# A change to a kernel

A Trainium2 kernel in raw Bass. Each change is traced through the code before it is run; then its result is given, and at the end why.

## The inputs

The reference program's inputs, by name, type and shape:

~~~text
x: float32 [4, 256, 256]
ctx_512: float32 [4, 64, 64]
g_xattn: float32 [4]
g_ffn: float32 [4]
L0_xattn_Wq: float32 [2048, 256]
L0_xattn_w_kc_q: float32 [16, 128, 192]
L0_xattn_w_kc_kv: float32 [16, 128, 64]
L0_xattn_W_qr: float32 [16, 192, 64]
L0_xattn_W_kr: float32 [16, 64, 64]
L0_xattn_Wo: float32 [256, 2048]
L0_ffn_gate_w: float32 [16, 256]
L0_ffn_gate_b: float32 [16]
L0_ffn_w1: float32 [16, 176, 256]
L0_ffn_b1: float32 [16, 176]
L0_ffn_w2: float32 [16, 256, 176]
L0_ffn_b2: float32 [16, 256]
L0_ffn_w3: float32 [16, 176, 256]
L0_ffn_b3: float32 [16, 176]
L0_ffn_ws1: float32 [352, 256]
L0_ffn_bs1: float32 [352]
L0_ffn_ws2: float32 [256, 352]
L0_ffn_bs2: float32 [256]
L0_ffn_ws3: float32 [352, 256]
L0_ffn_bs3: float32 [352]
L1_xattn_Wq: float32 [2048, 256]
L1_xattn_w_kc_q: float32 [16, 128, 192]
L1_xattn_w_kc_kv: float32 [16, 128, 64]
L1_xattn_W_qr: float32 [16, 192, 64]
L1_xattn_W_kr: float32 [16, 64, 64]
L1_xattn_Wo: float32 [256, 2048]
L1_ffn_w1: float32 [1024, 256]
L1_ffn_b1: float32 [1024]
L1_ffn_w2: float32 [256, 1024]
L1_ffn_b2: float32 [256]
L2_xattn_Wq: float32 [256, 256]
L2_xattn_Wkv_expand: float32 [512, 64]
L2_xattn_Wout: float32 [256, 256]
L2_ffn_weight: float32 [256, 256]
L2_ffn_bias: float32 [256]
L3_xattn_Wq: float32 [256, 256]
L3_xattn_Wkv_expand: float32 [512, 64]
L3_xattn_Wout: float32 [256, 256]
L3_ffn_gate_w: float32 [256, 8]
L3_ffn_w_gate_up: float32 [8, 256, 1024]
L3_ffn_w_down: float32 [8, 512, 256]
L3_ffn_shared_gate_up: float32 [256, 1024]
L3_ffn_shared_down: float32 [512, 256]
~~~

## The kernel

This version passes the check below. Parts that the changes do not touch are left out, as marked.

~~~python
from contextlib import ExitStack
import numpy as np
import concourse.bass as bass
from concourse import mybir
P = 128
F32 = mybir.dt.float32
F32R = mybir.dt.float32r
BF16 = mybir.dt.bfloat16
I32 = mybir.dt.int32
ALU = mybir.AluOpType
ACT = mybir.ActivationFunctionType
AX = mybir.AxisListType.X
B, S, D = 4, 256, 256
L, DC = 64, 64
T = B * S // P
TB = S // P
KD = D // P
H = 16
NP = H // 2
HALF = B * S // 2
MAGIC = 12582912.0
MASKED = -2.0 ** 127
E3, TOP3, HID3 = 8, 2, 512
# ... lines 24 to 39 left out
PAIR_END = O_WO + 2 * D
# ... lines 41 to 47 left out
F_END = F_WO + 2 * D
VW = 34
class Count:
    def __init__(self, sem):
        self.sem, self.n, self.grow = sem, 0, None
# ... lines 53 to 56 left out
    def wait(self, eng, n=None):
# ... lines 58 to 65 left out
def mm3(pe, out, a, b, first=True, last=True):
    pe.matmul(out, a[0], b[0], start=first, stop=False)
    pe.matmul(out, a[0], b[1], start=False, stop=False)
    return pe.matmul(out, a[1], b[0], start=False, stop=last)
def program(nc, A, out, DR):
    with ExitStack() as top:
        phase = [""]
        def sbuf(ctx, name, shape, dt=F32):
            return ctx.enter_context(nc.sbuf_tensor(phase[0] + name, shape, dt))
        def kept(ctx, name, shape, dt=F32):
            return ctx.enter_context(nc.sbuf_tensor(phase[0] + name, shape, dt, side="right"))
        def split(ctx, name, shape):
            return sbuf(ctx, name + "_hi", shape, F32R), sbuf(ctx, name + "_lo", shape, F32R)
        def psum(ctx, name, shape, dt=F32):
            return ctx.enter_context(nc.psum_tensor(phase[0] + name, shape, dt))
        used = []
        def sem(ctx, name):
            used.append(nc.alloc_semaphore(phase[0] + name))
            return used[-1]
# ... lines 85 to 128 left out
        def norm(ctx, tag, banks, rooted=0, normalised=0):
# ... lines 130 to 135 left out
            def half(j):
                return slice(j // 2 * HALF, j // 2 * HALF + HALF)
# ... lines 138 to 171 left out
        def latent_rope(Y, AT):
            with ExitStack() as ctx:
# ... lines 174 to 199 left out
                FOLDED = TR[:, :, :].rearrange("p a n -> p (a n)")[:, 0:3 * B * L]
# ... lines 201 to 209 left out
                def half(j):
                    return slice(j // 2 * HALF, j // 2 * HALF + HALF)
                SECTIONS = (slice(O_WQ, O_KR), slice(O_KR, O_CK), slice(O_CK, PAIR_END))
                w_in = sem(ctx, "w_in")
# ... lines 214 to 640 left out
                    def _(act):
                        for n in range(B * ROUNDS):
                            b, r = divmod(n, ROUNDS)
                            act.wait_ge(z_ps, n + 1)
                            if b >= 2:
                                act.wait_ge(out_ps, TB * (b - 1))
                            act.activation(Z[0][:, b % 2, 2 * r * D:2 * (r + 1) * D], ZP[:, n % 4, :], ACT.Copy).then_inc(z_hi, 1)
                        early_root(act, measured, rooted)
# ... lines 649 to 711 left out
                    def _(pool):
                        pool.memset(AF[:, :, :, :].rearrange("p a j n -> p (a j n)"), 0.0).then_inc(padded, 1)
                        pool.tensor_tensor(KVF[:, :], KV[0][0:DC, :].bitcast(F32), KV[1][0:DC, :].bitcast(F32), ALU.add).then_inc(kv_whole, 1)
                        for i in range(scattered, TILES0):
                            scatter(pool, i)
                        for t in range(T):
                            pool.wait_ge(taken[t // (T // 2)], 32)
                            pool.tensor_tensor(XN[:, t, :], SUM[:, t, :], XN[:, t, :], ALU.add).then_inc(whole, 1)
# ... lines 720 to 815 left out
        def attend(tag, GS, values, gate, scale, causal, ahead, WT, ASUM):
            with ExitStack() as ctx:
# ... lines 818 to 842 left out
                with nc.Block() as block:
                    if ahead:
                        @block.sync
                        def _(sp):
                            fetch_ahead(sp, ahead, fetched)
# ... lines 848 to 925 left out
                    def _(pool):
                        for t in range(T):
                            pool.wait_ge(ssum, 2 * t + 2)
                            if t >= 2:
                                pool.wait_ge(turned, t - 1)
                            pool.tensor_tensor(wide(PROB[:, t % 2, :]), wide(DIFF[:, t % 2, :]), SM[:, t % 2, 2, :].unsqueeze(2).broadcast_to((P, H, L)), ALU.mult).then_inc(normed, 1)
                    @block.vector
                    def _(dve):
                        def z_low(n):
                            b, r = divmod(n, ROUNDS)
                            at = slice(2 * r * D, 2 * (r + 1) * D)
# ... lines 937 to 957 left out
                        for i in range(T + 2):
# ... lines 959 to 967 left out
                            if 1 <= i <= T:
                                at = (i - 1) % 2
                                dve.wait_ge(at_hi, i)
                                dve.tensor_tensor(AT[1][:, at, :], flat(TR), AT[0][:, at, :].bitcast(F32), ALU.subtract).then_inc(at_lo, 1)
# ... lines 972 to 978 stand in the diff
                KB = split(ctx, "KB", [P, B, 2, 512])
                QT = split(ctx, "QT", [P, 2, B * S])
# ... lines 981 to 1010 left out
                def spread(dst, src):
                    return (dst.rearrange("p (h l) -> p h l", h=8), src.bitcast(F32).unsqueeze(1).broadcast_to((P, 8, L)),
                            MASKH[:, :].unsqueeze(2).broadcast_to((P, 8, L)), ALU.mult)
                def keys_at(b, j):
                    return slice(j * B * L + b * L, j * B * L + (b + 1) * L)
                with nc.Block() as block:
                    if following:
                        @block.sync
                        def _(sp):
                            next_weights["load"](sp)
# ... lines 1021 to 1026 stand in the diff
                        for j in range(2):
                            c = 2 * B * L + j * P
                            last = mm3(pe, TR[:, 0, j * B * L:(j + 1) * B * L].rearrange("p (b l) -> p b l", b=B), (CWS[0][:, c:c + P], CWS[1][:, c:c + P]), latent)
                        last.then_inc(kv_ps, 1)
                        for b in range(B):
                            twice = [part[:, 2 * b * L:2 * (b + 1) * L] for part in CWS]
                            c = 2 * B * L + D
                            last = mm3(pe, VBANK[b // 2][:, (b % 2) * D:(b % 2 + 1) * D], twice, (CWS[0][:, c:c + D], CWS[1][:, c:c + D]))
# ... lines 1035 to 1037 left out
                        for u in range(4):
                            half, j = divmod(u, 2)
                            pe.wait_ge(nrm["ready"], 2 * (half + 1))
# ... lines 1041 to 1111 left out
                    def _(act):
# ... lines 1113 to 1124 left out
                        for u in range(4):
                            half, j = divmod(u, 2)
                            act.wait_ge(q_ps, u + 1)
                            act.activation(QT[0][:, j, half * HALF:(half + 1) * HALF], QBANK[u], ACT.Copy).then_inc(q_hi, 1)
                        for i in range(STEPS):
# ... lines 1130 to 1135 left out
                            if 2 <= i:
# ... lines 1137 to 1140 left out
                                act.activation(CTS[:, t % 2, :], OP[:, 0:D], ACT.Copy).then_inc(ct_out, 1)
# ... lines 1142 to 1147 left out
                    def _(pool):
# ... lines 1149 to 1154 left out
                        if following:
                            pool.wait_ge(fetched, 32)
                            pool.wait_ge(kv_ps, 3)
                            pool.tensor_copy(CWS[0][:, :], CW[:, :]).then_inc(w_split, 1)
                            pool.wait_ge(w_split, 1)
                            pool.tensor_tensor(CWS[1][:, :], CW[:, :], CWS[0][:, :].bitcast(F32), ALU.subtract).then_inc(w_split, 1)
                            pool.wait_ge(q_ps, 4)
# ... lines 1162 to 1167 stand in the diff
                        dve.wait_ge(k_hi, 1)
                        dve.tensor_tensor(KL[:, :], TR[:, 0, :], KH[:, :].bitcast(F32), ALU.subtract).then_inc(k_lo, 1)
# ... lines 1170 to 1175 left out
                        for u in range(4):
                            half, j = divmod(u, 2)
                            at = slice(half * HALF, (half + 1) * HALF)
                            dve.wait_ge(q_hi, u + 1)
                            dve.tensor_tensor(QT[1][:, j, at], QBANK[u], QT[0][:, j, at].bitcast(F32), ALU.subtract).then_inc(q_lo, 1)
                        def shift(t):
# ... lines 1182 to 1186 left out
                            dve.tensor_tensor(wide(E[:, t % 4, :]), wide(scores(t)), SM[:, t % 2, 0, :].unsqueeze(2).broadcast_to((P, H, L)), ALU.subtract).then_inc(shifted, 1)
# ... lines 1188 to 1212 left out
        def ternary(gate, WT, ASUM, ahead, split_ahead):
            NF = 8
            with ExitStack() as ctx:
# ... lines 1216 to 1221 left out
                HF = sbuf(ctx, "HF", [P, 2, HALF])
                HS = split(ctx, "HS", [P, NF, B * S])
                UP = psum(ctx, "UP", [P, 4, 512])
                NB = psum(ctx, "NB", [P, 4, 512])
# ... lines 1226 to 1228 left out
                CW, QO, CWS, WQ, VB = split_ahead
# ... lines 1230 to 1233 left out
                up_done, gelu_done, h_hi, h_lo = (sem(ctx, s) for s in ("up_done", "gelu_done", "h_hi", "h_lo"))
                down_done, added, stats = sem(ctx, "down_done"), sem(ctx, "added"), sem(ctx, "stats")
                measured, rooted = sem(ctx, "measured"), sem(ctx, "first_roots")
                CHUNKS = [(half, f) for half in range(2) for f in range(NF)]
# ... lines 1238 to 1240 left out
                with nc.Block() as block:
                    @block.sync
                    def _(sp):
                        sp.dma_start(B1[:, :], A["f1_b1"]).then_inc(b_in, 16)
                        sp.dma_start(B2[:, :], A["f1_b2"]).then_inc(b_in, 16)
                        fetch_ahead(sp, ahead, fetched)
# ... lines 1247 to 1326 left out
                    def _(pe):
# ... lines 1328 to 1331 left out
                        def up(n):
                            half, f = CHUNKS[n]
# ... lines 1334 to 1343 left out
                            last.then_inc(up_done, 1)
                        def down(t):
# ... lines 1346 to 1355 left out
                            last.then_inc(down_done, 1)
                        for n in range(FIRST):
                            up(n)
                        for t in range(T):
                            down(t)
                            for n in range(FIRST + 2 * t, min(FIRST + 2 * t + 2, 2 * NF)):
                                up(n)
                        keep_busy(pe, UP[:, 0, :], 14)
        def rounded(dve, count, dst, tmp, src, inv):
            count.inc(dve.tensor_scalar(tmp, src, inv, MAGIC, ALU.mult, ALU.add))
            count.wait(dve)
# ... lines 1367 to 1372 stand in the diff
            WQ = sbuf(ctx, "WQ8", [P, KD, D], BF16)
            WM = sbuf(ctx, "WM", [P, 4, KD])
            WMH = sbuf(ctx, "WMH", [P, KD], F32R)
            WML = sbuf(ctx, "WML", [P, KD])
            IDENTR = sbuf(ctx, "IDENTR", [P, P], F32R)
            WSC = split(ctx, "WSC", [P, KD, P])
            BI = sbuf(ctx, "BI", [P, D])
            BIG = sbuf(ctx, "BIG", [P, D])
            loaded, wst = sem(ctx, "int8_loaded"), Count(sem(ctx, "int8_weight_steps"))
            def load(sp):
                sp.dma_start(WF[:, :, :], A["f2_w"].rearrange("(k p) d -> p k d", p=P)).then_inc(loaded, 16)
                sp.dma_start(BI[:, :], A["f2_bias"]).then_inc(loaded, 16)
                sp.wait_ge(loaded, 32)
            def greatest(dve):
                dve.wait_ge(loaded, 32)
# ... lines 1388 to 1408 left out
        def int8(gate, ahead, prepared):
            WQ, IDENTR, WSC, BIG = prepared
            with ExitStack() as ctx:
# ... lines 1412 to 1432 left out
                with nc.Block() as block:
                    @block.sync
                    def _(sp):
                        fetch_ahead(sp, ahead, fetched)
                    @block.gpsimd
                    def _(pool):
                        pool.wait_ge(x_ready, 2)
                        pool.tensor_tensor(X[:, 4:8, :], X[:, 4:8, :], BIG[:, :].unsqueeze(1).broadcast_to((P, 4, D)), ALU.add).then_inc(bias_added, 1)
                        for t in range(T):
                            pool.wait_ge(ysteps, t + 1)
                            if t == 0:
                                pool.wait_ge(bias_first, 1)
                            if t == 4:
                                pool.wait_ge(bias_added, 1)
                            pool.tensor_tensor(X[:, t, :], X[:, t, :], YS[:, t % 4, :], ALU.add).then_inc(added, 1)
                    @block.scalar
                    def _(act):
                        nrm["deviation"](act)
                        act.wait_ge(wt_ps, 1)
                        act.activation(WQT[:, :, :].rearrange("p k o -> p (k o)"), WP[:, :], ACT.Copy).then_inc(wt_ready, 1)
                        for h in range(2):
                            act.wait_ge(xt_ps, h + 1)
                            act.activation(XQT[:, :, h * HALF:(h + 1) * HALF], TP[:, h, :].rearrange("p (k n) -> p k n", k=KD), ACT.Copy).then_inc(xt_sb, 1)
                        early_root(act, measured, rooted)
# ... lines 1457 to 1493 left out
                    def _(pe):
# ... lines 1495 to 1513 left out
                        for t in range(T):
# ... lines 1515 to 1518 left out
                                last = pe.matmul(OP[:, t % 4, 0:D], XQT[:, k, t * P:(t + 1) * P], WQT[:, k, :], start=k == 0, stop=k == KD - 1)
# ... lines 1520 to 1531 stand in the diff
                HF = sbuf(ctx, "HF", [P, HID3])
                HT = sbuf(ctx, "HT", [P, 2, HID3])
                XB = sbuf(ctx, "XB", [P, NB, ROW])
                XTB = sbuf(ctx, "XTB", [P, 2, D])
# ... lines 1536 to 1545 left out
                CMP = sbuf(ctx, "CMP", [P, 2, T * E * E])
# ... lines 1547 to 1556 left out
                EI = sbuf(ctx, "EI", [P, NT], I32)
                GU = psum(ctx, "GU", [P, 2, 512])
                DN = psum(ctx, "DN", [P, 2, 512])
                HP = psum(ctx, "HP", [P, 512])
# ... lines 1561 to 1566 stand in the diff
                steps = Count(sem(ctx, "norm_steps"))
                logits_ps, r_shift, r_exp = sem(ctx, "logits_in_psum"), sem(ctx, "router_shifted"), sem(ctx, "router_exp")
                route = Count(sem(ctx, "router_steps"))
                tri_ready, chosen, counted = sem(ctx, "tri_ready"), sem(ctx, "chosen"), sem(ctx, "counted")
                slots_ready, weights_ready, experts_ready = sem(ctx, "slots_ready"), sem(ctx, "weights_ready"), sem(ctx, "experts_ready")
                ids_set, copied = sem(ctx, "ids_set"), sem(ctx, "rows_copied")
                scattered, rows_in = sem(ctx, "scattered"), [sem(ctx, f"rows_in_{j}") for j in range(NB)]
                up_done, silu_done, h_full, h_turned, h_out = (sem(ctx, s) for s in ("up_done", "silu_done", "h_full", "h_turned", "h_out"))
                x_turned, x_out, down_done = sem(ctx, "x_turned"), sem(ctx, "x_out"), sem(ctx, "down_done")
                shared_added, y_ready = sem(ctx, "shared_added"), sem(ctx, "y_ready")
                stored, summed = sem(ctx, "stored"), sem(ctx, "summed")
                NBANK = (GU[:, 0, :], GU[:, 1, :], DN[:, 0, :], DN[:, 1, :])
                ITEMS = T + NT
# ... lines 1580 to 1585 stand in the diff
                    @block.sync
                    def _(sp):
                        sp.dma_start(RW[:, :, :], A["f3_router"]).then_inc(small_in, 16)
                        sp.dma_start(BEFORE[:, :], A["before8"]).then_inc(small_in, 16)
# ... lines 1590 to 1599 stand in the diff
                            sp.dma_start(XB[:, i % NB, :], DR["rows3"][i * P:(i + 1) * P, :]).then_inc(rows_in[i % NB], 16)
                            if i == NB - 1:
                                sp.wait_ge(shared_added, T)
# ... lines 1603 to 1605 left out
                    def _(pool):
                        pool.memset(ONEB[:, :], 1.0).then_inc(tri_ready, 1)
                        pool.memset(CHOSEN[:, :, :].rearrange("p t e -> p (t e)"), 0.0).then_inc(tri_ready, 1)
                        pool.wait_ge(ids_in, 16)
# ... lines 1610 to 1615 stand in the diff
                        pool.wait_ge(slots_ready, 1)
                        for k in range(2):
                            for t in range(T):
                                pool.indirect_dma_start(DR["rows3"][:, :], bass.IndirectOffsetOnAxis(ap=SLOT[:, k, t:t + 1], axis=0),
                                                        XE[:, k, t, :], None).then_inc(scattered, 16)
                        pool.wait_ge(stored, 16)
                        for i in range(NT):
# ... lines 1623 to 1625 left out
                            pool.indirect_dma_start(out[:, :], bass.IndirectOffsetOnAxis(ap=XB[:, i % NB, D:D + 1].bitcast(I32), axis=0),
                                                    YB[:, i % 3, :], None, bounds_check=B * S - 1, oob_is_err=False, compute_op=ALU.add).then_inc(summed, 16)
                        pool.wait_ge(summed, 16 * NT)
# ... lines 1629 to 1654 stand in the diff
                            tiles = slice(T // 2 * h, T // 2 * (h + 1))
                            if h == 1:
# ... lines 1657 to 1659 left out
                            for t in range(T // 2 * h, T // 2 * (h + 1)):
                                dve.tensor_scalar(XE[:, 0, t, 0:D], X[:, t, :], MOM[:, t, 0:1], RSTD[:, t:t + 1],
                                                  ALU.subtract, ALU.mult).then_inc(xn_ready, 1)
                        for j in (1, 3):
                            dve.wait_ge(xt_turned, j + 1)
                            dve.tensor_copy(XTF[:, 1, half(j)], NBANK[j]).then_inc(xt_b, 1)
# ... lines 1666 to 1672 left out
                        dve.tensor_tensor(PR[:, 0, :, :], LOG, row(0), ALU.subtract).then_inc(r_shift, 1)
# ... lines 1674 to 1685 left out
                        def rank():
                            eq2 = CMP[:, 1, :].rearrange("p (t n) -> p t n", t=T)
                            did(dve.tensor_tensor(eq2, eq2, BEFORE[:, :].unsqueeze(1).broadcast_to((P, T, E * E)), ALU.mult))
                            did(dve.tensor_tensor(CMP[:, 0, :], CMP[:, 0, :], CMP[:, 1, :], ALU.add))
                            did(dve.tensor_reduce(PR[:, 1, :, :].rearrange("p t e -> p (t e)"), CMP[:, 0, :].rearrange("p (n j) -> p n j", j=E), AX, ALU.add))
                            dve.wait_ge(tri_ready, 3)
                            dve.tensor_scalar(CHOSEN[:, 0:T, :], PR[:, 1, :, :], float(TOP3), None, ALU.is_lt).then_inc(chosen, 1)
                        def weigh():
                            did(dve.scalar_tensor_tensor(out=PR[:, 3, :, :], in0=PR[:, 1, :, :], scalar=float(TOP3), in1=PR[:, 2, :, :], op0=ALU.is_lt, op1=ALU.mult))
                            did(dve.tensor_reduce(SM[:, 3, :], PR[:, 3, :, :], AX, ALU.add))
                            did(dve.reciprocal(SM[:, 4, :], SM[:, 3, :]))
                            did(dve.tensor_tensor(PR[:, 3, :, :], PR[:, 3, :, :], row(4), ALU.mult))
                            did(dve.tensor_scalar(PR[:, 3, :, :], PR[:, 3, :, :], GATE[:, gate:gate + 1], None, ALU.mult))
                            for k in range(2):
                                route.inc(dve.scalar_tensor_tensor(out=WEIGHTS[:, k, :, :], in0=PR[:, 1, :, :], scalar=float(k), in1=PR[:, 3, :, :], op0=ALU.is_equal, op1=ALU.mult))
                            route.wait(dve)
                            dve.tensor_reduce(XE[:, :, :, D + 1:D + 2].rearrange("p k t o -> p k (t o)"), WEIGHTS[:, :, :, :], AX, ALU.add).then_inc(weights_ready, 1)
                        def place():
# ... lines 1704 to 1706 left out
                            did(dve.tensor_scalar(TE[:, 2, :], TE[:, 1, :], MAGIC, None, ALU.subtract))
# ... lines 1708 to 1715 left out
                        def owners():
                            did(dve.tensor_tensor(TE[:, 3, :], TE[:, 0, :], TE[:, 2, :], ALU.add))
# ... lines 1718 to 1727 stand in the diff
                            if n >= T + 2:
                                dve.wait_ge(up_done, n - 1)
                            dve.tensor_copy(XTB[:, n % 2, :], XP[:, 0:D]).then_inc(x_out, 1)
                        def finish(n):
                            dve.wait_ge(down_done, n + 1)
                            src = DN[:, n % 2, 0:D]
                            if n < T:
                                dve.scalar_tensor_tensor(out=X[:, n, :], in0=src, scalar=GATE[:, gate:gate + 1], in1=X[:, n, :], op0=ALU.mult, op1=ALU.add).then_inc(shared_added, 1)
                            else:
                                i = n - T
# ... lines 1738 to 1752 stand in the diff
                        for j in range(4):
                            pe.wait_ge(xn_ready, T // 2 * (j // 2 + 1))
                            for q in range(T // 2):
                                t = j // 2 * (T // 2) + q
                                last = pe.transpose(NBANK[j][:, q * P:(q + 1) * P], XE[:, 0, t, (j % 2) * P:(j % 2 + 1) * P], IDENT[:, :])
                            last.then_inc(xt_turned, 1)
                        pe.wait_ge(small_in, 16 * SMALL)
                        for t in range(T):
                            if t % (T // 2) == 0:
                                pe.wait_ge(xt_a, t // (T // 2) + 1)
                                pe.wait_ge(xt_b, t // (T // 2) + 1)
                            for k in range(KD):
                                last = pe.matmul(LG[:, t * E:(t + 1) * E], XTF[:, k, t * P:(t + 1) * P], RW[:, k, :], start=k == 0, stop=k == KD - 1)
# ... lines 1766 to 1773 stand in the diff
                            pe.matmul(PF[:, 0:(T + 1) * E], TRI[:, :], CHOSEN[:, :, :].rearrange("p t e -> p (t e)"), start=True, stop=False, skip_group_check=True)
# ... lines 1775 to 1828 stand in the diff
        def routed_many(gate, STAGE, MARKED, YB, IDX, stage_in):
            E, NT, NB, NY, HID, ROW = E0, TILES0, 12, 23, HID0, ROW0
            IN_STAGE = 55
            EARLY, EVERY = 3, 8
            ORDER = [("shared", t) for t in range(EARLY)]
# ... lines 1834 to 1837 left out
            ITEMS = len(ORDER)
            AT_TILE = [n for n, (kind, _) in enumerate(ORDER) if kind == "tile"]
            WS = STAGE[:, 0:SHARED0]
            XTF = STAGE[:, F_END:F_END + KD * B * S].rearrange("p (k n) -> p k n", k=KD)
            OHA = MARKED[:, :].bitcast(BF16).rearrange("p (t q e) -> p t q e", t=5, e=E)
            XB = MARKED[:, 0:NB * ROW].rearrange("p (i n) -> p i n", i=NB)
            def result(i):
                place = i % NY
# ... lines 1846 to 1855 left out
            with ExitStack() as ctx:
                W = sbuf(ctx, "W", [P, E, WIDTH0])
# ... lines 1858 to 1861 left out
                XTB = sbuf(ctx, "XTB", [P, 2, D])
                GB = sbuf(ctx, "GB", [P, 2, 2 * HID])
                HG = sbuf(ctx, "HG", [P, 2, 2 * HID])
                HF = sbuf(ctx, "HF", [P, 2, HID + 1])
                HFS = sbuf(ctx, "HFS", [P, 2, 2 * HID + 1])
                HT = sbuf(ctx, "HT", [P, 2, 3 * P])
# ... lines 1868 to 1883 left out
                CW = sbuf(ctx, "WEIGHT", [P, T, E])
# ... lines 1885 to 1915 left out
                up_done, biased, silu_done, h_full, h_turned, h_out = (sem(ctx, s) for s in ("up_done", "biased", "silu_done", "h_full", "h_turned", "h_out"))
                x_turned, x_out, down_done = sem(ctx, "x_turned"), sem(ctx, "x_out"), sem(ctx, "down_done")
                shared_added, y_ready = sem(ctx, "shared_added"), sem(ctx, "y_ready")
# ... lines 1919 to 1925 left out
                def half(j):
                    return slice(j // 2 * HALF, j // 2 * HALF + HALF)
# ... lines 1928 to 2010 left out
                        def silu(n):
                            kind, i = ORDER[n]
                            if kind == "shared":
                                act.wait_ge(up_done, n + 1)
                            else:
                                act.wait_ge(biased, i + 1)
                            if n >= 2:
                                act.wait_ge(h_full, n - 1)
                            src = GU[:, 0, 0:2 * HID] if kind == "shared" else GB[:, n % 2, 0:HID]
                            act.activation(HG[:, n % 2, 0:hidden(n)], src, ACT.Silu).then_inc(silu_done, 1)
# ... lines 2021 to 2160 left out
                        def x_copy(i):
                            dve.wait_ge(x_turned, i + 1)
                            if i >= 2:
                                dve.wait_ge(up_done, AT_TILE[i - 2] + 1)
                            dve.tensor_copy(XTB[:, i % 2, :], XP[:, 0:D]).then_inc(x_out, 1)
                        def finish(n, t):
                            dve.wait_ge(down_done, n + 1)
                            dve.scalar_tensor_tensor(out=X[:, t, :], in0=DN[:, n % 2, 0:D], scalar=GATE[:, gate:gate + 1], in1=X[:, t, :], op0=ALU.mult, op1=ALU.add).then_inc(shared_added, 1)
# ... lines 2169 to 2210 left out
                        def count():
                            keep_busy(pe, RL[:, :], 7)
                            pe.wait_ge(chosen, 1)
                            pe.matmul(RA[:, 0:(T + 1) * E], TRI[:, :], CHOSEN[:, :, :].rearrange("p t e -> p (t e)"), start=True, stop=False, skip_group_check=True)
                            for t in range(T):
                                last = pe.matmul(PLACE[:, t + 1:T + 1, :], ONEB[:, :], CHOSEN[:, t, :].unsqueeze(1).broadcast_to((P, T - t, E)), start=False, stop=t == T - 1, skip_group_check=True)
                            last.then_inc(counted, 1)
# ... lines 2218 to 2253 left out
                        def turn_x(i):
                            pe.wait_ge(rows_in[i % NB], 16 * (i // NB + 1))
                            if i > 0:
                                pe.wait_ge(x_out, i)
                            for k in range(KD):
                                last = pe.transpose(XP[:, k * P:(k + 1) * P], XB[:, i % NB, k * P:(k + 1) * P], IDENT[:, :])
                            last.then_inc(x_turned, 1)
# ... lines 2261 to 2318 left out
        with ExitStack() as ctx:
            phase[0] = "attn0_"
            turned_input(ctx)
            Y = split(ctx, "Y", [P, NP * D])
            AT = split(ctx, "AT", [P, NP * B * S])
# ... lines 2324 to 2327 left out
        phase[0] = "ffn0_"
# ... lines 2329 to 2334 stand in the diff
            stage_in = sem(top, "stage_in")
            phase[0] = "ffn0_"
            pending = routed_many(4, STAGE, MARKED, YB, IDX, stage_in)
            leftover = results.pop_all()
        with ExitStack() as mid:
            CW = sbuf(mid, "CW", [DC, 2 * B * L + 2 * D])
            QO = sbuf(mid, "QO", [P, 4, D])
            HM = sbuf(mid, "HEADMASK", [P, 8])
            ASUM = sbuf(mid, "ASUM", [P, 4])
            with ExitStack() as layer1:
# ... lines 2345 to 2347 left out
                with ExitStack() as ctx:
# ... lines 2349 to 2354 left out
                    def latent_values(b, pair):
                        at = slice(pair * D, (pair + 1) * D)
                        return (KVB[0][:, b, :], KVB[1][:, b, :]), (Y[0][:, at], Y[1][:, at])
                    phase[0] = "attn1_"
                    attend("a1", GS, latent_values, 1, 1.0, False, [(WT, A["f1_w"])], WT, ASUM)
                phase[0] = "kept23_"
                CWS = kept(mid, "CWS_hi", [DC, 2 * B * L + 2 * D], F32R), kept(mid, "CWS_lo", [DC, 2 * B * L + 2 * D], F32R)
                WQ = kept(mid, "WQ_hi", [P, 2, D], F32R), kept(mid, "WQ_lo", [P, 2, D], F32R)
                VB = kept(mid, "VB", [P, B, NP, VW])
                phase[0] = "ffn1_"
                ternary(5, WT, ASUM, [(CW[:, :], A["a2_cw"]), (HM[:, :], A["headmask"]), (QO[:, :, :], A["a2_qo"])], (CW, QO, CWS, WQ, VB))
            clear_semaphores()
            phase[0] = "layer23_"
# ... lines 2368 to 2381 stand in the diff
    return np.repeat(np.sin(f), 2, axis=-1).astype(np.float32), np.repeat(np.cos(f), 2, axis=-1).astype(np.float32)
def mixed_rows(a):
    a = a[list(CHANNELS)].reshape(3, 2, 1, 32, -1)
    return np.repeat(a, 2, 2).reshape(3, P, -1).transpose(1, 0, 2)
def constants():
    sin, cos = rope_table(L, DC)
    sin = np.concatenate([-sin[:, :DC // 2], sin[:, DC // 2:]], axis=1)
    qsin, qcos = rope_table(S, CQ)
# ... lines 2390 to 2435 left out
def expert_weights(a):
    def up(g, u):
        return np.concatenate([g.T.reshape(KD, P, -1), u.T.reshape(KD, P, -1)], 2).transpose(1, 0, 2).reshape(P, -1)
# ... lines 2439 to 2492 left out
~~~

## The check

Each version is built for the chip and then run in the instruction-level simulator with its race detector on. The run must end, and the outputs must be finite and agree with the reference within bounds. A version can fail by a data race, a semaphore race, a deadlock, NaN or inf, wrong values, a read of memory that it has not written, or a refusal by the build. The simulator fills memory that was never written with NaN and refuses most reads of bytes that still belong to an earlier tile.

## Change 1, to the kernel above

~~~diff
--- before.py
+++ after.py
@@ -972,7 +972,7 @@
                             if i < T:
                                 z_low(2 * i + 1)
                         add(T - 1)
-        def plain_attend(tag, gate, CW, QO, MASKH, CWS, WQ, VB, following=None, next_weights=None, normalised=0):
+        def plain_attend(tag, gate, CW, QO, MASKH, CWS, WQ, VB, following=None, next_weights=None, normalised=0, next_shared=None):
             with ExitStack() as ctx:
                 KH = sbuf(ctx, "KH", [P, 2 * B * L], F32R)
                 KL = sbuf(ctx, "KL", [P, 2 * B * L], F32R)
@@ -1021,6 +1021,10 @@
                             sp.dma_start(CW[:, :], A[following + "_cw"]).then_inc(fetched, 16)
                             sp.dma_start(QO[:, 0:2, :], A[following + "_qo"][:, 0:2, :]).then_inc(fetched, 16)
                             sp.wait_ge(fetched, 32)
+                    else:
+                        @block.sync
+                        def _(sp):
+                            next_shared["load"](sp)
                     @block.tensor
                     def _(pe):
                         latent = [part[:, 0:2 * B * L].rearrange("p (b a l) -> p b a l", b=B, a=2)[:, :, 0, :] for part in CWS]
@@ -1162,6 +1166,8 @@
                             pool.tensor_copy(WQ[0][:, :, :], QO[:, 0:2, :]).then_inc(w_split, 1)
                             pool.wait_ge(w_split, 3)
                             pool.tensor_tensor(WQ[1][:, :, :], QO[:, 0:2, :], WQ[0][:, :, :].bitcast(F32), ALU.subtract).then_inc(w_split, 1)
+                        if next_shared:
+                            next_shared["halve"](pool)
                     @block.vector
                     def _(dve):
                         nrm["vector"](dve)
@@ -1367,6 +1373,18 @@
             count.inc(dve.tensor_scalar(tmp, tmp, MAGIC, 127.0, ALU.subtract, ALU.min))
             count.wait(dve)
             return dve.tensor_scalar(dst, tmp, -128.0, None, ALU.max)
+        def shared_weights(ctx, PARTS):
+            RAW = sbuf(ctx, "RAW", [P, KD * 2 * HID3])
+            loaded, halves = sem(ctx, "shared_loaded"), sem(ctx, "shared_halves")
+            def load(sp):
+                sp.dma_start(RAW[:, :], A["f3_w"][E3][:, 0:KD * 2 * HID3]).then_inc(loaded, 16)
+                sp.wait_ge(loaded, 16)
+            def halve(pool):
+                pool.wait_ge(loaded, 16)
+                pool.tensor_copy(PARTS[0], RAW[:, :]).then_inc(halves, 1)
+                pool.wait_ge(halves, 1)
+                pool.tensor_tensor(PARTS[1], RAW[:, :], PARTS[0].bitcast(F32), ALU.subtract).then_inc(halves, 1)
+            return dict(load=load, halve=halve)
         def int8_weights(ctx, gate):
             WF = sbuf(ctx, "WF", [P, KD, D])
             WR = sbuf(ctx, "WR", [P, KD, D])
@@ -1520,12 +1538,14 @@
                             last.then_inc(out_ps, 1)
                         pe.wait_ge(scaled_steps, 1)
                         keep_busy(pe, SP[:, :], 20)
-        def routed(gate):
+        def routed(gate, WS):
             E, NT, NB, ROW = E3, TILES3, 6, ROW3
             UPW = KD * 2 * HID3
             WIDTH = UPW + HID3 // P * D
             with ExitStack() as ctx:
-                W = sbuf(ctx, "W", [P, E + 1, WIDTH])
+                W = sbuf(ctx, "W", [P, E, WIDTH])
+                WD = sbuf(ctx, "WD", [P, WIDTH - UPW])
+                XT = split(ctx, "XT", [P, KD, B * S])
                 XE = sbuf(ctx, "XE", [P, 2, T, ROW])
                 XTF = XN[:, :, :].rearrange("p t d -> p (t d)").rearrange("p (k n) -> p k n", k=KD)
                 HG = sbuf(ctx, "HG", [P, HID3])
@@ -1561,6 +1581,7 @@
                 XP = psum(ctx, "XP", [P, 512])
                 LG = psum(ctx, "LG", [P, 512])
                 PF = psum(ctx, "PF", [P, 512])
+                xt_hi, xt_lo = sem(ctx, "xt_hi"), sem(ctx, "xt_lo")
                 small_in, ids_in = sem(ctx, "small_in"), sem(ctx, "ids_in")
                 w_in, shared_in = sem(ctx, "w_in"), sem(ctx, "shared_in")
                 std_ready, xn_ready, xt_turned, xt_a, xt_b = (sem(ctx, s) for s in ("std_ready", "xn_ready", "xt_turned", "xt_by_act", "xt_by_dve"))
@@ -1580,6 +1601,9 @@
                 LOG = LG[:, 0:T * E].rearrange("p (t e) -> p t e", t=T)
                 PLACE = PF[:, 0:(T + 1) * E].rearrange("p (t e) -> p t e", t=T + 1)
                 SMALL = 4
+                LATER = XB[:, :, :].rearrange("p i n -> p (i n)")
+                HIDDEN = [LATER[:, c * HALF:(c + 1) * HALF] for c in range(3)] + [HF[:, :], CMP[:, 0, :], CMP[:, 1, :], HT[:, 0, :], HT[:, 1, :]]
+                PAIRS = ((GU[:, 0, :], GU[:, 1, :]), (HP[:, :], XP[:, :]))
                 def half(j):
                     return slice(j // 2 * HALF, j // 2 * HALF + HALF)
                 with nc.Block() as block:
@@ -1590,10 +1614,11 @@
                         sp.dma_start(TRIF[:, :], A["earlier"]).then_inc(small_in, 16)
                         sp.dma_start(COUNTUP[:, :], A["count_up"]).then_inc(small_in, 16)
                         sp.dma_start(IDS[:, :], A["token_ids"]).then_inc(ids_in, 16)
-                        sp.dma_start(W[:, E, :], A["f3_w"][E]).then_inc(shared_in, 16)
+                        sp.dma_start(WD[:, :], A["f3_w"][E][:, UPW:WIDTH]).then_inc(shared_in, 16)
                         for e in range(E):
                             sp.dma_start(W[:, e, :], A["f3_w"][e]).then_inc(w_in, 16)
                         sp.wait_ge(scattered, 16 * 2 * T)
+                        sp.wait_ge(down_done, T // 2)
                         for i in range(NT):
                             if i >= NB:
                                 sp.wait_ge(summed, 16 * (i - NB + 1))
@@ -1610,6 +1635,10 @@
                         for k in range(2):
                             pool.tensor_copy(XE[:, k, :, D:D + 1].bitcast(I32), IDS[:, :].unsqueeze(2)).then_inc(ids_set, 1)
                         pool.wait_ge(ids_set, 2)
+                        for j in range(4):
+                            pool.wait_ge(xt_b if j % 2 else xt_a, j // 2 + 1)
+                            pool.wait_ge(xt_hi, j + 1)
+                            pool.tensor_tensor(XT[1][:, j % 2, half(j)], XTF[:, j % 2, half(j)], XT[0][:, j % 2, half(j)].bitcast(F32), ALU.subtract).then_inc(xt_lo, 1)
                         pool.wait_ge(xn_ready, T)
                         pool.wait_ge(copied, 1)
                         pool.wait_ge(weights_ready, 1)
@@ -1629,26 +1658,34 @@
                     @block.scalar
                     def _(act):
                         act.activation(STD[:, T // 2:T], MOM[:, T // 2:T, 1], ACT.Sqrt, bias=EPS[:, 0:1]).then_inc(std_ready, 1)
-                        for j in (0, 2):
+                        for j in range(4):
                             act.wait_ge(xt_turned, j + 1)
-                            act.activation(XTF[:, 0, half(j)], NBANK[j], ACT.Copy).then_inc(xt_a, 1)
+                            if j % 2 == 0:
+                                act.activation(XTF[:, 0, half(j)], NBANK[j], ACT.Copy).then_inc(xt_a, 1)
+                            else:
+                                act.wait_ge(xt_b, j // 2 + 1)
+                            act.activation(XT[0][:, j % 2, half(j)], NBANK[j], ACT.Copy).then_inc(xt_hi, 1)
                         act.wait_ge(r_shift, 1)
                         act.activation(PR[:, 1, :, :], PR[:, 0, :, :], ACT.Exp).then_inc(r_exp, 1)
                         def silu(n):
                             act.wait_ge(up_done, n + 1)
                             if n > 0:
                                 act.wait_ge(h_full, n)
-                            act.activation(HG[:, :], GU[:, 0, :], ACT.Silu).then_inc(silu_done, 1)
+                            act.activation(HG[:, :], PAIRS[n % 2][0] if n < T else GU[:, 0, :], ACT.Silu).then_inc(silu_done, 1)
                         def h_copy(n):
-                            act.wait_ge(h_turned, n + 1)
-                            if n >= 2:
+                            act.wait_ge(h_turned, n - T + 1)
+                            if n < T + 2:
+                                act.wait_ge(down_done, T)
+                            else:
                                 act.wait_ge(down_done, n - 1)
                             act.activation(HT[:, n % 2, :], HP[:, :], ACT.Copy).then_inc(h_out, 1)
-                        for n in range(ITEMS):
+                        for s in range(T):
+                            silu(s)
+                            if s == 0:
+                                act.activation(XE[:, 1, :, 0:D], XE[:, 0, :, 0:D], ACT.Copy).then_inc(copied, 1)
+                        for n in range(T, ITEMS):
                             silu(n)
                             h_copy(n)
-                            if n == 0:
-                                act.activation(XE[:, 1, :, 0:D], XE[:, 0, :, 0:D], ACT.Copy).then_inc(copied, 1)
                     @block.vector
                     def _(dve):
                         for h in range(2):
@@ -1718,10 +1755,13 @@
                             did(dve.tensor_tensor(PAST[:, :, :], COUNTUP[:, :].unsqueeze(2).broadcast_to((P, NT, E)), TE[:, 3, :].unsqueeze(1).broadcast_to((P, NT, E)), ALU.is_ge))
                             did(dve.tensor_reduce(EIF[:, :], PAST[:, :, :], AX, ALU.add))
                             dve.tensor_scalar(EI[:, :], EIF[:, :], float(E - 1), None, ALU.min).then_inc(experts_ready, 1)
+                        def shared_full(s):
+                            dve.wait_ge(silu_done, s + 1)
+                            dve.tensor_tensor(HIDDEN[s], PAIRS[s % 2][1], HG[:, :], ALU.mult).then_inc(h_full, 1)
                         def full(n):
                             dve.wait_ge(silu_done, n + 1)
-                            if n > 0:
-                                dve.wait_ge(h_turned, n)
+                            if n > T:
+                                dve.wait_ge(h_turned, n - T)
                             dve.tensor_tensor(HF[:, :], GU[:, 1, :], HG[:, :], ALU.mult).then_inc(h_full, 1)
                         def x_copy(n):
                             dve.wait_ge(x_turned, n - T + 1)
@@ -1738,15 +1778,26 @@
                                 if i >= 3:
                                     dve.wait_ge(summed, 16 * (i - 2))
                                 dve.tensor_scalar(YB[:, i % 3, :], src, XB[:, i % NB, D + 1:D + 2], None, ALU.mult).then_inc(y_ready, 1)
-                        BETWEEN = {0: rank, 1: weigh, 2: place, 3: owners}
-                        for n in range(ITEMS):
-                            if n + 1 >= T and n + 1 < ITEMS:
+                        rank()
+                        shared_full(0)
+                        weigh()
+                        shared_full(1)
+                        place()
+                        shared_full(2)
+                        shared_full(3)
+                        owners()
+                        for s in range(4, T):
+                            shared_full(s)
+                            finish(s - 4)
+                        for n in range(4, T):
+                            finish(n)
+                        x_copy(T)
+                        for n in range(T, ITEMS):
+                            if n + 1 < ITEMS:
                                 x_copy(n + 1)
                             full(n)
-                            if n > 0:
+                            if n > T:
                                 finish(n - 1)
-                            if n in BETWEEN:
-                                BETWEEN[n]()
                         finish(ITEMS - 1)
                     @block.tensor
                     def _(pe):
@@ -1766,8 +1817,6 @@
                         last.then_inc(logits_ps, 1)
                         flat = W[:, :, :].rearrange("p e n -> p (e n)")
                         def weights(e, at, n):
-                            if isinstance(e, int):
-                                return W[:, e, at:at + n]
                             return flat[:, bass.ds(e * WIDTH + at, n)]
                         def count():
                             pe.wait_ge(chosen, 1)
@@ -1775,54 +1824,81 @@
                             for t in range(T):
                                 last = pe.matmul(PLACE[:, t + 1:T + 1, :], ONEB[:, :], CHOSEN[:, t, :].unsqueeze(1).broadcast_to((P, T - t, E)), start=False, stop=t == T - 1, skip_group_check=True)
                             last.then_inc(counted, 1)
-                        def up(n, e):
-                            if n > 0:
-                                pe.wait_ge(h_full, n)
-                            if n >= T:
-                                pe.wait_ge(x_out, n - T + 1)
+                        def shared_up(s):
+                            h, c = divmod(s, 4)
+                            pe.wait_ge(xt_hi, 2 * h + 2)
+                            pe.wait_ge(xt_lo, 2 * h + 2)
+                            if s >= 2:
+                                pe.wait_ge(h_full, s - 1)
                             for m in range(2):
                                 for k in range(KD):
-                                    x = XTF[:, k, n * P:(n + 1) * P] if n < T else XTB[:, n % 2, k * P:(k + 1) * P]
-                                    last = pe.matmul(GU[:, m, :], x, weights(e, k * 2 * HID3 + m * HID3, HID3), start=k == 0, stop=k == KD - 1)
+                                    at = slice(k * 2 * HID3 + m * HID3 + c * P, k * 2 * HID3 + m * HID3 + (c + 1) * P)
+                                    last = mm3(pe, PAIRS[s % 2][m], (WS[0][:, at], WS[1][:, at]),
+                                               [x[:, k, h * HALF:(h + 1) * HALF] for x in XT], first=k == 0, last=k == KD - 1)
+                            last.then_inc(up_done, 1)
+                        def shared_down(t):
+                            h, q = divmod(t, T // 2)
+                            pe.wait_ge(h_full, 4 * h + 4)
+                            if t >= 2:
+                                pe.wait_ge(shared_added, t - 1)
+                            for c in range(HID3 // P):
+                                last = pe.matmul(DN[:, t % 2, 0:D], HIDDEN[4 * h + c][:, q * P:(q + 1) * P], WD[:, c * D:(c + 1) * D], start=c == 0, stop=c == HID3 // P - 1)
+                            last.then_inc(down_done, 1)
+                        def up(n, e):
+                            pe.wait_ge(h_full, n)
+                            pe.wait_ge(x_out, n - T + 1)
+                            for m in range(2):
+                                for k in range(KD):
+                                    last = pe.matmul(GU[:, m, :], XTB[:, n % 2, k * P:(k + 1) * P], weights(e, k * 2 * HID3 + m * HID3, HID3), start=k == 0, stop=k == KD - 1)
                             last.then_inc(up_done, 1)
                         def turn_x(n):
                             i = n - T
                             pe.wait_ge(rows_in[i % NB], 16 * (i // NB + 1))
                             if i > 0:
                                 pe.wait_ge(x_out, i)
+                            else:
+                                pe.wait_ge(h_full, T)
                             for k in range(KD):
                                 last = pe.transpose(XP[:, k * P:(k + 1) * P], XB[:, i % NB, k * P:(k + 1) * P], IDENT[:, :])
                             last.then_inc(x_turned, 1)
                         def turn_h(n):
                             pe.wait_ge(h_full, n + 1)
-                            if n > 0:
-                                pe.wait_ge(h_out, n)
+                            if n > T:
+                                pe.wait_ge(h_out, n - T)
                             for c in range(HID3 // P):
                                 last = pe.transpose(HP[:, c * P:(c + 1) * P], HF[:, c * P:(c + 1) * P], IDENT[:, :])
                             last.then_inc(h_turned, 1)
                         def down(n, e):
-                            pe.wait_ge(h_out, n + 1)
-                            if 2 <= n < T + 2:
+                            pe.wait_ge(h_out, n - T + 1)
+                            if n < T + 2:
                                 pe.wait_ge(shared_added, n - 1)
-                            elif n >= 2:
+                            else:
                                 pe.wait_ge(y_ready, n - T - 1)
                             for c in range(HID3 // P):
                                 last = pe.matmul(DN[:, n % 2, 0:D], HT[:, n % 2, c * P:(c + 1) * P], weights(e, UPW + c * D, D), start=c == 0, stop=c == HID3 // P - 1)
                             last.then_inc(down_done, 1)
+                        shared_up(0)
+                        shared_up(1)
+                        count()
+                        shared_up(2)
+                        shared_up(3)
                         pe.wait_ge(shared_in, 16)
+                        for s in range(4, T):
+                            shared_up(s)
+                            shared_down(s - 4)
+                        for t in range(4, T):
+                            shared_down(t)
+                        pe.wait_ge(experts_ready, 1)
+                        turn_x(T)
+                        pe.wait_ge(w_in, 16 * E)
                         before = None
-                        for n in range(ITEMS):
-                            if n == T:
-                                pe.wait_ge(w_in, 16 * E)
-                                pe.wait_ge(experts_ready, 1)
-                            e = E if n < T else pe.value_load(EI[0:1, n - T:n - T + 1], min_val=0, max_val=E - 1)
+                        for n in range(T, ITEMS):
+                            e = pe.value_load(EI[0:1, n - T:n - T + 1], min_val=0, max_val=E - 1)
                             up(n, e)
-                            if n + 1 >= T and n + 1 < ITEMS:
+                            if n + 1 < ITEMS:
                                 turn_x(n + 1)
-                            if n > 0:
+                            if n > T:
                                 down(n - 1, before)
-                            if n == 1:
-                                count()
                             turn_h(n)
                             before = e
                         down(ITEMS - 1, before)
@@ -2329,6 +2405,7 @@
         with ExitStack() as results:
             phase[0] = "kept_"
             STAGE = kept(top, "STAGE", [P, 2 * F_END])
+            STAGE_AT = nc.sbuf_top
             MARKED = kept(results, "MARKED", [P, 5 * E0 * P // 2])
             YB = kept(results, "YB", [P, 8, D])
             IDX = kept(results, "IDX", [P, TILES0], I32)
@@ -2368,14 +2445,16 @@
             turned_input(mid)
             phase[0] = "ffn2_"
             prepared, next_weights = int8_weights(mid, 6)
+            SHARED = [nc.alloc_sbuf_tensor_at(f"shared_up_{i}", [P, KD * 2 * HID3], F32R, offset=STAGE_AT + i * KD * 2 * HID3 * 4)[:, :] for i in range(2)]
+            next_shared = shared_weights(mid, SHARED)
             for layer in (2, 3):
                 phase[0] = f"attn{layer}_"
-                plain_attend(f"a{layer}", layer, CW, QO, HM, CWS, WQ, VB, "a3" if layer == 2 else None, next_weights if layer == 2 else None, normalised=int(layer == 2))
+                plain_attend(f"a{layer}", layer, CW, QO, HM, CWS, WQ, VB, "a3" if layer == 2 else None, next_weights if layer == 2 else None, normalised=int(layer == 2), next_shared=next_shared if layer == 3 else None)
                 if layer == 2:
                     phase[0] = "ffn2_"
                     int8(6, [(QO[:, 2:4, :], A["a3_qo"][:, 2:4, :])], prepared)
         phase[0] = "ffn3_"
-        routed(7)
+        routed(7, SHARED)
 def rope_table(length, dim):
     inv = (np.float32(1.0) / np.power(np.float32(10000.0), np.arange(0, dim, 2, dtype=np.float32) / np.float32(dim))).astype(np.float32)
     f = np.arange(length, dtype=np.float32)[:, None] * inv[None, :]
~~~

### Trace

1. Diff inventory.
- `plain_attend`: gains `next_shared`, an `else` sync block that calls `load`, and a `halve` call on Pool.
- `shared_weights`: RAW [P, 2048], sems `shared_loaded` and `shared_halves`.
- `routed(gate, WS)`: W loses one expert; WD [P, 1024] and XT hi/lo [P, 2, 1024] are new, with sems `xt_hi` and `xt_lo`.
- LATER, HIDDEN (over XB, HF, CMP, HT) and PAIRS (GU, HP/XP banks).
- SP loads WD and waits `down_done` 4. Pool makes XT[1]. ACT copies four banks; silu/h_copy are renumbered.
- DVE gets `shared_full` and a new order. PE gets `shared_up`, `shared_down`, and renumbered turn_x, turn_h and down.
- STAGE_AT; two F32R tensors inside STAGE.

2. Layer 2/3 hunk. With `following` None only at layer 3, `next_shared` is set there, so `next_shared["load"](sp)` has a value. RAW is filled before `loaded` reaches 16. Pool waits 16, copies to PARTS[0], waits `halves` 1, subtracts into PARTS[1]. The same instruction pair is used on CWS, all in SBUF, so GpSimd's lack of PSUM access does not matter. The last increment has no waiter, but `routed` begins after this block ends. No clear stands between the allocation and layer 3.

3. Placement of PARTS. Each is 2048 floats, 8192 B; together 16384 B. STAGE has 2*F_END floats. Does it hold 4096? The layer 0 XTF is `STAGE[:, F_END:F_END + KD * B * S]`, 2048 floats past F_END, so F_END is at least 2048 and STAGE at least 16384 B: they fit. STAGE is on `top`, so nothing allocated in `mid` or `routed` gets those bytes. `nc.sbuf_top` is taken directly after the right-side allocation of STAGE, before MARKED, so the code intends its base. The attribute's meaning is not in the printed lines. Later uses of STAGE in left-out lines cannot be traced.

4. Space. W falls by 12288 B; WD adds 4096 and XT 16384: net +8192 B. RAW adds 8192 B in `mid`, gone before `routed`. The totals cannot be formed.

5. Transposes. PE fills GU0, GU1, DN0, DN1. ACT j=0 reads GU0 twice. At j=1 does ACT read GU1 beside DVE's `tensor_copy(XTF[:, 1, half(j)], NBANK[j])`? That would be a bank collision by the Trainium skill's PSUM page. `act.wait_ge(xt_b, j // 2 + 1)` waits 1, and at j=3 waits 2, after DVE's read. Closed.

6. Pool's XT[1]: j=0 waits xt_a 1, xt_hi 1; j=1 xt_b 1, xt_hi 2; j=2 xt_a 2, xt_hi 3; j=3 xt_b 2, xt_hi 4. XTF and XT[0] are both complete each time. It needs only `ids_in` and its own `ids_set` earlier, so no cycle with PE forms.

7. `shared_up`. s=0 waits xt_hi 2 and xt_lo 2 and writes GU0/GU1; ACT has finished those banks, and PE passed xt_b in the logits loop. s=1 writes HP and XP. s=2 waits h_full 1, which means silu(0) and shared_full(0) are done with GU. s=7 waits h_full 6, meaning s=5 left HP/XP. s=4 waits xt_hi 4, xt_lo 4. Weight slices: k*1024 + m*512 + c*128; last is 1024+512+384..2048, within the tensor and matching the g-then-u layout per k. Stationary is [128, 128], moving [128, 512], output one bank. mm3 starts at k=0 only, and m runs in separate banks, so no clear hits an open group.

8. Silu and product. silu(s) reads PAIRS[s%2][0] and waits h_full s before reusing HG. shared_full waits silu_done s+1. The output has hidden channels on partitions and 512 tokens along the row. HIDDEN[0..2] need 1536 floats of XB; 6*ROW with column D+1 in use is at least 1548. HF, CMP rows (8*8*8=512) and HT rows are 512 each.

9. Do HIDDEN bytes meet other users?
- CMP: rank's reads end before its result is used, and shared_full(4) follows rank and owners on DVE. The left-out place lines also precede it.
- XB: SP waits `down_done` 4, after tokens 0..3 have used HIDDEN[0..3]; rows arrive only then.
- HF: full(8) waits silu_done 9, behind up(8), which PE issues after every shared_down; DVE has also passed finish(7).
- HT: h_copy(8) and h_copy(9) wait `down_done` 8, so HIDDEN[6..7] are finished. h_copy(10) waits 9, down(8) done.

10. `shared_down`. t=0 waits h_full 4 and writes DN0; xt_hi 4 was waited at shared_up(4). t=2 waits shared_added 1; t=4 waits h_full 8 and shared_added 3; t=7 waits 6. Lhs is HIDDEN[4h+c] columns q*128, rhs WD c*256: the contraction is over hidden chunk c, output token by D. `shared_in` 16 covers WD.

11. Deadlock question on order. PE: up0, up1, count, up2, up3, then pairs. DVE: rank, full0, weigh, full1, place, full2, full3, owners. count needs `chosen` from rank, which needs only ACT's exp, issued before any silu. place needs `counted`, which PE gives before up2. At s=5, PE up waits h_full 4, reached before owners; finish(1) waits down_done 2, issued after up5, whose product DVE takes first. shared_down(4) waits h_full 8, from shared_full(7), before finish(3). No cycle.

12. Routed items. experts_ready comes from owners. turn_x(8) waits h_full 8, so XP is free, and rows_in[0] 16. Its scatters need weights_ready, slots_ready and `copied`, which ACT gives after silu(0). x_copy(8) waits x_turned 1. up(8) waits h_full 8, x_out 1. turn_h(8) waits h_full 9, so HP, last used at s=7, is free. h_copy(8) waits h_turned 1; down(8) waits h_out 1 and shared_added 7 (DN0 read by finish(6)); down(9) waits 8; down(10) waits y_ready 1. full(9) waits h_turned 1; turn_h(9) waits h_out 1. At the last item, turn_x and x_copy are both skipped by the same bound, and finish(ITEMS-1) meets down(ITEMS-1). Counts agree.

13. Storing. SP waits shared_added 8 at i=5; DVE gives all eight before x_copy(8), so SP is not held by a later row.

14. Weighing. No fault follows from the printed lines. The riskiest access is the reuse of XB for HIDDEN[0..2] while rows arrive, closed by `sp.wait_ge(down_done, T // 2)`. What is left is the unseen space total and the raw placement over STAGE. A pass is forecast.

Verdict before the run: it passes the check (chance of passing: 82 in 100).

### Result

The version passed the check. It also gave the right result on a Trainium2 chip.

## Why change 1 passed

A near version failed with a data race:

~~~text
PsumBankConflict: PSUM bank conflict (core 0): Activation READ(ffn3_GU) and the earlier DVE READ(ffn3_GU) both use PSUM bank 1, partitions 0-31, and nothing orders them: the earlier instruction is DVE instruction #949 and engine Activation is only synchronized with DVE instructions through #943.
Prior Instruction I-13323 : DVE TensorCopy wait:S[ffn3_xt_turned]>=2 out=[dt.float32@XN_set+1024:[[2048, 128], [1, 512]]] in=[dt.float32@ffn3_GU_set+512:[[1024, 128], [1, 512]]]  update:S[ffn3_xt_by_dve]++1
[cut]
~~~

From that version to this one:

~~~diff
--- before.py
+++ after.py
@@ -1663,4 +1663,6 @@
                             if j % 2 == 0:
                                 act.activation(XTF[:, 0, half(j)], NBANK[j], ACT.Copy).then_inc(xt_a, 1)
+                            else:
+                                act.wait_ge(xt_b, j // 2 + 1)
                             act.activation(XT[0][:, j % 2, half(j)], NBANK[j], ACT.Copy).then_inc(xt_hi, 1)
                         act.wait_ge(r_shift, 1)
~~~

The likeliest break was the transposed-input copy. Before the change ACT took `NBANK[0]` and `NBANK[2]` and DVE took `NBANK[1]` and `NBANK[3]`, so the two never read one bank. The change makes ACT read all four, because `XT[0]` needs every bank, while DVE still copies banks 1 and 3 into `XTF`. Waiting on `xt_turned` orders each reader after PE, not one reader after the other.

`act.wait_ge(xt_b, j // 2 + 1)` orders them: at j=1 it needs 1, at j=3 it needs 2, and each increment is attached to DVE's copy of that bank.

The near version lacks only the `else` and this wait. Its message names an Activation read and the DVE TensorCopy #949, which waits `xt_turned` 2 and updates `xt_by_dve`, both in bank 1 of `GU`; ACT was synchronised with DVE only through #943. The deciding rule, stated by the message and by the Trainium skill's PSUM page, is that two engines' accesses to one bank and quadrant must be ordered, reads against reads included.

The later reuse also holds: `sp.wait_ge(down_done, T // 2)` waits for the first four down projections before rows overwrite `XB`. No run shown removes that wait.

The trace in hindsight. The forecast was right, and step 5 decided it: it asked about ACT and DVE on `NBANK[1]` and closed it with the line whose absence fails in the near version. Step 11 says of `rank` that it "needs only ACT's exp", which is false: `rank` also has `dve.wait_ge(tri_ready, 3)`. Two Pool memsets supply 2 of those increments; the third stands in left-out lines, so that step's freedom from a cycle rested partly on them. Step 3 rested on the unprinted meaning of `nc.sbuf_top`, and step 4 could not form a total. The pass settles the placement, space and cycle doubts for this build, and the chip run gave the right result.

To carry over. When a change makes a second engine read a PSUM bank that another engine already reads, check that one reader is ordered after the other; a shared wait on the producer does not order them, and the PSUM rule covers two reads.
